# A change to a kernel

A Trainium2 kernel in raw Bass. Each change is traced through the code before it is run; then its result is given, and at the end why.

## The kernel

This version passes the check below. Parts that the changes do not touch are left out, as marked.

~~~python
# ... lines 1 to 4 stand in the diff
F32 = mybir.dt.float32
I32 = mybir.dt.int32
I16 = mybir.dt.int16
BF16 = mybir.dt.bfloat16
ALU = mybir.AluOpType
ACT = mybir.ActivationFunctionType
AX = mybir.AxisListType
NB, SQ, D, SK = 32, 32, 256, 257
NH, DH = 16, 16
P = 128
NT = NB * SQ // P
BT = P // SQ
KT = D // P
NG = NH // 4
FF = 768
FT = FF // P
QB = 32
NE, FE = 8, 352
FCH = [(0, 128), (128, 128), (256, 96)]
T_ALL = NT * P
MB = (2 * T_ALL - NE) // P + NE
# ... lines 26 to 28 left out
LN_EPS = 1e-5
C_ID, C_HEADQ, C_HEAD, C_ROW, C_EQ, C_CAUSAL, C_SLOPE, C_EXP8, C_LAST, C_HALF, C_ONES, C_QUARTER, C_HEAD8, C_PAIR, C_SEL = (
    0, 128, 256, 260, 264, 296, 328, 332, 340, 356, 372, 404, 408, 416, 418)
C_END = 482
E_BELOW, E_ONES, E_IOTA, E_TRI, E_K128, E_J128, E_J, E_TOK, E_TILE, E_DUMMY = (
# ... lines 34 to 39 stand in the diff
    eng.wait_ge(sem, value)
def alone(eng, sem):
    eng.sem_inc(sem, 1)
class Steps:
    def __init__(self, sem):
        self.sem, self.base, self.n = sem, 0, 0
    def enter(self, i, first, per):
        self.start, self.per, self.first = self.base + self.n, per, first
# ... lines 48 to 51 left out
    def done(self, ins):
# ... lines 53 to 57 left out
    def link(self, eng, ins):
        eng.wait_ge(self.sem, self.done(ins))
class Uses:
    def __init__(self, order):
        self.index, self.first = {}, {}
        for n, (kind, t, b) in enumerate(order):
            self.index[kind, t, b] = n + 1
    def filled(self, kind, t, b):
# ... lines 66 to 71 stand in the diff
            return where.enter_context(nc.sbuf_tensor(name, shape, dt))
        def sem(name):
            return ctx.enter_context(nc.semaphore(name))
        psum = ctx.enter_context(nc.psum_tensor("psum", [P, 8, 512], F32))
        bank = [psum[:, i, :] for i in range(8)]
        cst = sb("cst", [P, C_END])
# ... lines 78 to 106 stand in the diff
        run(lambda s: experts(nc, a, sb, s, bank, c, x, w, loaded, ex, stored, out))
class Consts:
    def __init__(self, cst):
        self.ident = cst[:, C_ID:C_ID + P]
        self.headq = cst[:, C_HEADQ:C_HEADQ + P]
        self.head = cst[:, C_HEAD:C_HEAD + 4]
        self.row = cst[:, C_ROW:C_ROW + 4]
        self.eq = cst[:, C_EQ:C_EQ + SQ]
        self.causal = cst[:, C_CAUSAL:C_CAUSAL + SQ]
        self.slope = cst[:, C_SLOPE:C_SLOPE + NG]
        self.exp8 = cst[:, C_EXP8:C_EXP8 + 8]
        self.last = cst[0:16, C_LAST:C_LAST + 16]
        self.half = cst[:, C_HALF:C_HALF + 16]
        self.head8 = cst[:, C_HEAD8:C_HEAD8 + 8]
        self.quarter = cst[:, C_QUARTER:C_QUARTER + 4]
        self.ones = cst[:, C_ONES:C_ONES + SQ]
        self.sel = cst[:, C_SEL:C_SEL + 64]
        self.pair = cst[:, C_PAIR:C_PAIR + 2]
class ContextTiles:
    def __init__(self, sb, sem):
        self.turned = [sb(f"near_turned{i}", [P, BT, KT, SK]) for i in range(2)]
        self.rows = [sb(f"near_rows{i}", [P, BT, 2, D]) for i in range(2)]
        self.turned_loaded = [sem(f"turned_loaded{i}") for i in range(4)]
        self.rows_loaded = [sem(f"rows_loaded{i}") for i in range(4)]
class ExpertTiles:
    def __init__(self, sb, ready):
        self.w1, self.w2 = sb("ex_w1", [P, NE, KT, 2 * FE]), sb("ex_w2", [P, NE, len(FCH), D])
        self.cst = sb("ex_cst", [P, E_END])
        self.cst_loaded, self.w1_loaded, self.w2_loaded = ready
        cst = self.cst
        self.below = cst[:, E_BELOW:E_BELOW + P]
        self.ones = cst[:, E_ONES:E_ONES + P]
        self.iota = cst[:, E_IOTA:E_IOTA + P]
        self.tri = cst[:, E_TRI:E_TRI + NE * NE].rearrange("p (e f) -> p e f", e=NE)
        self.k128 = cst[:, E_K128:E_K128 + 8]
        self.j128 = cst[:, E_J128:E_J128 + MB + 1]
        self.j = cst[:, E_J:E_J + MB]
        self.tok = cst[:, E_TOK:E_TOK + 1]
        self.tile = cst[:, E_TILE:E_TILE + NT]
        self.dummy = cst[:, E_DUMMY:E_DUMMY + 1]
# ... lines 147 to 151 left out
             "protos", "fus", "fus_b"),
    "router": ("router",),
# ... lines 154 to 160 stand in the diff
        PER = NBLK // (BT * (NT - 2))
        N = NT * BT
# ... lines 163 to 176 left out
        prob = [sb(f"prob{i}", [P, NG, SK]) for i in range(2)]
        mx, negm = sb("mx", [P, BT, NG]), sb("negm", [P, BT, NG])
        esum, rden = [sb(f"esum{i}", [P, BT, NG]) for i in range(2)], sb("rden", [P, BT, NG])
        pT = [sb(f"pT{i}", [P, NG, 2, P]) for i in range(2)]
# ... lines 181 to 184 left out
        oT, xn, xT = sb("oT", [P, KT, P]), sb("xn", [P, D]), sb("xT", [P, KT, P])
        stat, mv, rstd = sb("stat", [P, 6]), sb("mv", [P, 2]), sb("rstd", [P, 1])
        veps = sb("veps", [P, 1])
# ... lines 188 to 191 left out
        st = Steps(sem("xa_dve_steps"))
# ... lines 193 to 195 left out
        v_full, v_done = sem("v_full"), sem("v_done")
        misc_full, misc_done = sem("misc_full"), sem("misc_done")
        s_full, s_done, qbd_ready = sem("s_full"), sem("s_done"), sem("qbd_ready")
        negm_ready, p_ready = sem("negm_ready"), sem("p_ready")
        pt_full, pt_done = sem("pt_full"), [sem("pt0_done"), sem("pt1_done")]
        pv_done, keys_read = sem("pv_done"), sem("keys_read")
        var_ready, rstd_ready, xn_ready = sem("var_ready"), sem("rstd_ready"), sem("xn_ready")
        dist_ready, bias_ready = sem("dist_ready"), sem("bias_ready")
        last_ready, rden_ready, oT_ready = sem("last_ready"), sem("rden_ready"), sem("oT_ready")
# ... lines 205 to 207 left out
        for t in range(NT + 1):
            for kind in [("xT", t + 1), ("q", t + 1)]:
                if t + 1 < NT:
                    uses[kind] = len(uses) + 1
# ... lines 212 to 218 stand in the diff
            @block.sync
            def _(sp):
                sp.dma_start(cst[:], a["cst"]).then_inc(cst_loaded, 16)
                sp.dma_start(x[:], a["x"]).then_inc(x_loaded, 16)
                for name in GROUPS["xattn"]:
                    sp.dma_start(w[name][:], a[name]).then_inc(loaded["xattn"], 16)
                sp.dma_start(last_T[:], a["ctx_last_T"]).then_inc(pos_loaded, 16)
# ... lines 226 to 246 left out
            def _(pool):
# ... lines 248 to 261 left out
                def quantise(i):
                    at = slice(i * PER, (i + 1) * PER)
# ... lines 264 to 270 left out
                for n in range(N):
# ... lines 272 to 279 left out
                        quantise(n - BT)
                    if n == FINAL:
# ... lines 282 to 288 stand in the diff
                def xT_copy(t):
                    act.wait_ge(misc_full, uses["xT", t])
                    nc.scalar.copy(xT[:], misc[:, 0:D].rearrange("p (k n) -> p k n", k=KT)).then_inc(misc_done, 1)
                def keys(n, m):
                    act.wait_ge(k_full[m], n + 1)
                    at_least(act, s_full, 4 * (n - 2) + 4)
                    nc.scalar.copy(kT[n % 2][:, m, :], kv[m][:, 0:SK]).then_inc(k_done[m], 1)
# ... lines 296 to 310 left out
                for n in range(N + 2):
# ... lines 312 to 324 left out
                    if n < N:
                        act.wait_ge(v_full, n + 1)
                        at_least(act, pv_done, n - BT + 1)
                        nc.scalar.copy(v[b][:], kv[0][:].rearrange("p (k n) -> p k n", k=2)).then_inc(v_done, 1)
                    exps(n - 1, 3)
                    if b == 1 and t + 1 < NT:
# ... lines 331 to 337 stand in the diff
                pe.wait_ge(cst_loaded, 16)
                def turn_x(t):
                    pe.wait_ge(xn_ready, t + 1)
                    pe.wait_ge(misc_done, uses["xT", t] - 1)
# ... lines 342 to 431 left out
                for n in range(N + 4):
# ... lines 433 to 454 left out
                    if n == N - 1:
                        pe.wait_ge(k_done[1], N)
                        ratio.pe_start(pe)
                        pe.wait_ge(v_done, N)
# ... lines 459 to 463 left out
                ratio.pe(pe, -1)
# ... lines 465 to 471 stand in the diff
                def norm_stats(t):
                    st.link(dve, nc.vector.bn_stats(stat[:], x[:, t, :]))
                    st.link(dve, nc.vector.bn_aggr(mv[:], stat[:]))
                    nc.vector.tensor_scalar(veps[:], mv[:, 1:2], LN_EPS, None, ALU.add).then_inc(var_ready, 1)
                def norm(t):
                    dve.wait_ge(rstd_ready, t + 1)
# ... lines 478 to 499 left out
                def spread_queries(t):
                    dve.wait_ge(misc_full, uses["q", t])
                    at_least(dve, s_full, 4 * BT * (t - 1))
                    for m in range(KT):
                        src = misc[:, P * m:P * m + P].rearrange("p (b q) -> p b q", b=BT)
# ... lines 505 to 578 left out
                for n in range(N + 3):
# ... lines 580 to 606 left out
                    if n in (FINAL, FINAL + 1):
                        ratio.norm_apply(dve, n - FINAL)
                    if n == N:
                        ratio.dve_row(dve)
# ... lines 611 to 618 stand in the diff
    return ins
def project_qk(nc, dst, weight, xT):
# ... lines 621 to 625 left out
def project_tokens(nc, dst, lhs_T, weight):
    n = weight.shape[1]
    for k in range(n):
        ins = nc.tensor.matmul(dst[:, 0:D], lhs_T[:, k, :], weight[:, k, :], start=(k == 0), stop=(k == n - 1))
    return ins
def spread_heads(eng, kbd, kT, head):
    src = kT[:].rearrange("p (b k) -> p b k", b=BT)
# ... lines 633 to 640 left out
def per_batch(nc, dst, left, right, col, first):
    for m in range(KT):
        for b in range(BT):
            for f in range(2):
                lo, at = 64 * f, col + P * m
# ... lines 646 to 654 left out
def weigh_values(nc, dst, pT, vbd, c):
    for i in range(NG):
        for pair in range(2):
            for two in range(2):
                rows, n = slice(64 * pair, 64 * pair + 64), 4 * i + 2 * two
                ins = nc.tensor.matmul(
                    dst[64 * two:64 * two + 64, pair, :].rearrange("p (b n) -> p b n", b=2)[:, :, 33 * i:33 * i + 33],
                    pT[rows, n:n + 2, :].rearrange("p h q -> p (h q)"),
                    vbd[rows, 2 * (2 * (i % 2) + i // 2) + two, :, :], start=(i == 0), stop=True,
                    skip_group_check=True)
    return ins
def turn_blocks(nc, pT, prob):
    return nc.vector.transpose(pT[:].rearrange("p n q -> p (n q)"), prob[:].rearrange("p n k -> p (n k)"))
def shares(src):
    return src[:].rearrange("p j (b n) -> p (j b) n", b=2)[:, :, 0:33 * NG].rearrange("p b (i n) -> p i b n", i=NG)
def own_heads(nc, o, src, rden):
    for h in range(4):
        own, at = slice(SQ * h, SQ * h + SQ), DH * (h % 2)
        ins = nc.vector.tensor_tensor(
            o[own, :].rearrange("p (b i d) -> p i b d", b=BT, i=NG),
            shares(src)[own, :, :, at:at + DH],
            rden[own, :].rearrange("p (i b) -> p i b", b=BT).unsqueeze(3).broadcast_to([SQ, NG, BT, DH]), ALU.mult)
# ... lines 677 to 691 left out
def there(u, count=NT):
    return not isinstance(u, int) or 0 <= u < count
class RatioAttention:
    def __init__(self, nc, sb, sem, psum, bank, c, x, w, loaded):
        xn, xT = [sb(f"xn{i}", [P, D]) for i in range(2)], [sb(f"xT{i}", [P, KT, P]) for i in range(3)]
        stat, mv = sb("stat", [P, 6]), [sb(f"mv{i}", [P, 2]) for i in range(2)]
        veps, rstd = [sb(f"veps{i}", [P, 1]) for i in range(2)], [sb(f"rstd{i}", [P, 1]) for i in range(2)]
# ... lines 699 to 701 left out
        kbd, k2bd = ([sb(f"{name}{i}", [P, KT, BT, 4, SQ]) for i in range(2)] for name in ("kbd", "k2bd"))
        v, vbd = sb("v", [P, D]), [sb(f"vbd{i}", [P, 2 * NG, 2, 33]) for i in range(2)]
        square, inverse, num, prob, pT = ([sb(f"{name}{i}", [P, NH, SQ]) for i in range(2)]
                                          for name in ("square", "inverse", "num", "prob", "pT"))
        mx, sums, rden = sb("mx", [P, NH]), sb("sums", [P, NG * BT]), sb("rden", [P, NG * BT])
        o_own, o, oT = sb("o_own", [P, D]), sb("o", [P, D]), [sb(f"oT{i}", [P, KT, P]) for i in range(2)]
        s_banks, x_bank, qk_bank, v_bank, o_banks, y_bank = psum[:, 0:2, :], *bank[4:7], psum[:, 2:4, :], bank[7]
        eps = sb("eps", [P, 1])
        st = Steps(sem("dve_steps"))
        consts_set, marked, row_full, row_ready = sem("consts_set"), sem("marked"), sem("row_full"), sem("row_ready")
        var_ready, rstd_ready, xn_ready = sem("var_ready"), sem("rstd_ready"), sem("xn_ready")
        xT_full, xT_done, qk_full, qk_done = sem("xT_full"), sem("xT_done"), sem("qk_full"), sem("qk_done")
        k_ready, kbd_ready, k2_ready = sem("k_ready"), sem("kbd_ready"), sem("k2_ready")
        v_full, v_done, vbd_ready = sem("v_full"), sem("v_done"), sem("vbd_ready")
        s_full, s_read, inverse_ready = sem("s_full"), sem("s_read"), sem("inverse_ready")
        den_ready, ratio_ready, masked_ready = sem("den_ready"), sem("ratio_ready"), sem("masked_ready")
        sub_ready, p_ready, pT_ready = sem("sub_ready"), sem("p_ready"), sem("pT_ready")
        o_full, o_read, o_ready, oT_ready = sem("o_full"), sem("o_read"), sem("o_ready"), sem("oT_ready")
        y_full, y_done, bias_added = sem("y_full"), sem("y_done"), sem("bias_added")
# ... lines 721 to 731 left out
        def pool_step(pool, u):
# ... lines 733 to 748 left out
            if there(u + 1):
                n = u + 1
                pool.wait_ge(s_read, n + 1)
                pool.wait_ge(inverse_ready, n + 1)
                at_least(pool, p_ready, n - 1)
                nc.gpsimd.tensor_tensor(num[n % 2][:], square[n % 2][:], inverse[n % 2][:], ALU.mult) \
                    .then_inc(ratio_ready, 1)
                pool.wait_ge(ratio_ready, n + 1)
# ... lines 757 to 773 stand in the diff
                at_least(act, v_full, n - 2)
                nc.scalar.copy(xT[n % 3][:], x_bank[:, 0:D].rearrange("p (k t) -> p k t", k=KT)) \
                    .then_inc(xT_done, 1)
            if there(u + 1):
                act.wait_ge(kbd_ready, u + 2)
                nc.scalar.activation(k2bd[(u + 1) % 2][:], kbd[(u + 1) % 2][:], ACT.Square).then_inc(k2_ready, 1)
            if there(u + 2):
# ... lines 781 to 783 left out
                for m in range(KT):
                    at = P * (KT + m)
# ... lines 786 to 789 left out
                for m in range(KT):
                    at = P * m
                    nc.scalar.activation(q2T[n % 2][:, m, :], qk_bank[:, at:at + P], ACT.Square,
                                         bias=w["ra_bqk"][:, m:m + 1])
                    ins = nc.scalar.activation(qm2T[n % 2][:, m, :], qk_bank[:, at:at + P], ACT.Identity,
# ... lines 795 to 803 stand in the diff
                at_least(act, ratio_ready, n - 1)
                nc.scalar.activation(in_banks(inverse[n % 2]), s_banks[:, :, D:2 * D], ACT.Identity, bias=eps[:]) \
                    .then_inc(den_ready, 1)
                nc.scalar.activation(in_banks(square[n % 2]), s_banks[:, :, 0:D], ACT.Square, scale=0.5) \
                    .then_inc(s_read, 1)
                act.wait_ge(v_full, n + 1)
                at_least(act, vbd_ready, n)
                nc.scalar.copy(v[:], v_bank[:, 0:D]).then_inc(v_done, 1)
        def pe_start(pe):
            pe.wait_ge(loaded["ratio"], 16 * len(GROUPS["ratio"]))
            pe.wait_ge(consts_set, 1)
            for k in range(KT):
# ... lines 816 to 821 stand in the diff
                pe.wait_ge(xn_ready, n + 1)
                at_least(pe, xT_done, n)
                turn_tokens(nc, x_bank, xn[n % 2], c).then_inc(xT_full, 1)
            if there(u + 2):
                n = u + 2
                pe.wait_ge(xT_done, n + 1)
# ... lines 828 to 830 left out
            if there(u + 1):
                n = u + 1
                pe.wait_ge(kbd_ready, n + 1)
                pe.wait_ge(qk_done, n + 1)
# ... lines 835 to 839 left out
                per_batch(nc, s_banks, ones, heads_apart(k2bd[n % 2]), D, False).then_inc(s_full, 1)
# ... lines 841 to 855 stand in the diff
            at_least(dve, xn_ready, n - 1)
            st.link(dve, nc.vector.bn_aggr(mv[i][:], stat[:]))
            nc.vector.tensor_scalar(veps[i][:], mv[i][:, 1:2], LN_EPS, None, ALU.add).then_inc(var_ready, 1)
        def norm_apply(dve, n):
            i = n % 2
            dve.wait_ge(rstd_ready, n + 1)
# ... lines 862 to 864 left out
        def features(dve, n):
# ... lines 866 to 875 left out
        def off_maximum(dve, n):
# ... lines 877 to 879 left out
            nc.vector.tensor_tensor(here[:], here[:], mx[:].unsqueeze(2).broadcast_to(flat), ALU.subtract) \
                .then_inc(sub_ready, 1)
        def dve_start(dve):
            dve.wait_ge(loaded["ratio"], 16 * len(GROUPS["ratio"]))
            st.done(nc.vector.memset(eps[:], 1e-6))
            st.done(nc.vector.tensor_copy(wide[:], w["ra_bv"][:].broadcast_to([P, KT, P])))
            st.link(dve, nc.vector.tensor_scalar(bq2[:], w["ra_bqk"][:, 0:KT], -2.0, None, ALU.mult))
            dve.sem_inc(consts_set, 1)
# ... lines 888 to 903 stand in the diff
                norm_apply(dve, u + 4)
            if there(u):
                dve.wait_ge(p_ready, u + 1)
                at_least(dve, o_full, u - 1)
                turn_blocks(nc, pT[u % 2], prob[u % 2]).then_inc(pT_ready, 1)
            if there(u + 1):
                n = u + 1
                dve.wait_ge(den_ready, n + 1)
                nc.vector.reciprocal(inverse[n % 2][:], inverse[n % 2][:]).then_inc(inverse_ready, 1)
# ... lines 913 to 919 stand in the diff
        def fsem(name):
            return sem("ff_" + name)
# ... lines 922 to 929 stand in the diff
        scale, inv, share = sb("scale", [P, 5]), sb("inv", [P, 5]), sb("share", [P, 5])
# ... lines 931 to 935 left out
        st = Steps(fsem("dve_steps"))
        act_steps = Steps(fsem("act_steps"))
        wt_full, wt_done = fsem("wt_full"), fsem("wt_done")
        veps_ready, rstd_ready = fsem("veps_ready"), fsem("rstd_ready")
        top_ready, top_turned = fsem("top_ready"), fsem("top_turned")
        most_ready, topall_full = fsem("most_ready"), fsem("topall_full")
        x_normed, x_1, xn_ready, xT_full, xT_done = (fsem("x_normed"), fsem("x_1"), fsem("xn_ready"), fsem("xT_full"),
                                                     fsem("xT_done"))
# ... lines 944 to 946 left out
        sig_used, h_1, o_1, o_ready, y_full = (fsem("sig_used"), fsem("h_1"), fsem("o_1"), fsem("o_ready"),
                                                 fsem("y_full"))
        def integers(piece):
            return piece.bitcast(I16).rearrange("p (n two) -> p n two", two=2)[:, :, 0]
        def piece_of(n):
# ... lines 952 to 958 stand in the diff
            i = n - 6
            return copy(w_down_T[:].rearrange("p f (o q) -> p (f o) q", q=P)[:, 4 * i:4 * i + 4, :], src)
# ... lines 961 to 966 stand in the diff
                for t in range(2):
                    sp.dma_start(cx.turned[t][:], a["ctx_T_tiles"][t]).then_inc(cx.turned_loaded[t], 16)
                    sp.dma_start(cx.rows[t][:], a["ctx_tiles"][t]).then_inc(cx.rows_loaded[t], 16)
            @block.gpsimd
# ... lines 971 to 978 stand in the diff
                    return nc.scalar.activation(piece, piece, ACT.Identity, bias=round_by[:], scale=inv[:, i:i + 1])
                def evict(n):
                    act.wait_ge(gu_full, n + 1)
# ... lines 982 to 990 stand in the diff
                    to_integers(xn[:, 2 * i:2 * i + 2, :], X).then_inc(x_1, 1)
                for i in range(NT // 2):
                    act.wait_ge(xT_full, i + 1)
                    src = bank[i % 2][:].rearrange("p (j k t) -> p j k t", j=2, k=KT)
                    for j in range(2):
                        at = P * (2 * i + j)
# ... lines 997 to 1018 left out
                for q in range(4):
                    for m in range(FT):
                        to_integers(gate[:, m, T // 4 * q:T // 4 * (q + 1)], O).then_inc(o_1, 1)
            @block.tensor
            def _(pe):
                def spread_top(i):
                    pe.wait_ge(top_ready, i + 1)
                    nc.tensor.transpose(turned_top, top[:, i:i + 1], c.ident).then_inc(top_turned, 1)
                    pe.wait_ge(most_ready, i + 1)
# ... lines 1028 to 1044 stand in the diff
                    pe.wait_ge(xn_ready, i + 1)
                    at_least(pe, xT_done, i - 1)
# ... lines 1047 to 1056 stand in the diff
                    for k in range(KT):
                        ins = nc.tensor.matmul(bank[2 + n % 6][:], wt[:, k, P * m:P * m + P],
                                               xT[:, k, 512 * h:512 * h + 512], start=(k == 0), stop=(k == KT - 1))
# ... lines 1060 to 1065 left out
                for t in range(NT):
                    for f in range(FT):
                        if t % (NT // 4) == 0:
                            pe.wait_ge(o_ready, FT * (4 * t // NT) + f + 1)
                        ins = nc.tensor.matmul(bank[t][:, 0:D], gate[:, f, P * t:P * t + P], w_down_T[:, f, :],
                                               start=(f == 0), stop=(f == FT - 1))
# ... lines 1072 to 1089 stand in the diff
                def top_of(i, n):
                    nc.vector.tensor_reduce(top[:, i:i + 1], peak[:, i, 0:n], AX.X, ALU.max).then_inc(top_ready, 1)
                def most_of(i):
                    dve.wait_ge(top_turned, i + 1)
                    nc.vector.tensor_reduce(most[0:1, i:i + 1], turned_top, AX.X, ALU.max).then_inc(most_ready, 1)
# ... lines 1095 to 1097 left out
                def scales(i, unit_of=None):
# ... lines 1099 to 1101 left out
                    else:
# ... lines 1103 to 1110 stand in the diff
                for i in range(NT // 2):
                    dve.wait_ge(x_1, i + 1)
                    piece = xn[:, 2 * i:2 * i + 2, :]
# ... lines 1114 to 1175 left out
        def sb(name, shape, dt=F32):
            return sb_("cx_" + name, shape, dt, own)
# ... lines 1178 to 1180 left out
        FIRST = -4
        xn, xT = [sb(f"xn{i}", [P, D]) for i in range(2)], [sb(f"xT{i}", [P, KT, P]) for i in range(2)]
        stat, mv = sb("stat", [P, 6]), [sb(f"mv{i}", [P, 2]) for i in range(2)]
        veps, rstd = [sb(f"veps{i}", [P, 1]) for i in range(2)], [sb(f"rstd{i}", [P, 1]) for i in range(2)]
        far = [sb(f"far{i}", [P, BT, KT, SK]) for i in range(2)], [sb(f"far_rows{i}", [P, BT, 2, D]) for i in range(2)]
        ctxT, rows = cx.turned + far[0], cx.rows + far[1]
        last = sb("last", [P, NT, D])
# ... lines 1188 to 1191 left out
        prob, esum = [sb(f"prob{i}", [P, SK]) for i in range(2)], [sb(f"esum{i}", [P, 1]) for i in range(2)]
        rden = [sb(f"rden{i}", [P, 1]) for i in range(2)]
        pT, mix, mixT = sb("pT", [P, 2, P]), sb("mix", [P, D]), sb("mixT", [P, KT, P])
        x_bank, k_bank, s_bank, p_bank, a_bank, m_bank, y_bank, c_bank = bank[0:8]
        st = Steps(csem("dve_steps"))
# ... lines 1197 to 1200 left out
        var_ready, rstd_ready, xn_ready = csem("var_ready"), csem("rstd_ready"), csem("xn_ready")
        xT_full, xT_done, k_full, k_done = csem("xT_full"), csem("xT_done"), csem("k_full"), csem("k_done")
        s_full, nb_ready, e_ready = csem("s_full"), csem("nb_ready"), csem("e_ready")
        p_full, p_done, a_full, mix_ready = csem("p_full"), csem("p_done"), csem("a_full"), csem("mix_ready")
        m_full, m_done, y_full, y_done = csem("m_full"), csem("m_done"), csem("y_full"), csem("y_done")
        bias_added = csem("bias_added")
# ... lines 1207 to 1403 left out
        def sb(name, shape, dt=F32):
            return sb_("sg_" + name, shape, dt, own)
# ... lines 1406 to 1409 left out
        xn, xT = [sb(f"xn{i}", [P, D]) for i in range(2)], sb("xT", [P, NT, KT, P])
        stat, mv = sb("stat", [P, 6]), [sb(f"mv{i}", [P, 2]) for i in range(2)]
        veps, rstd = [sb(f"veps{i}", [P, 1]) for i in range(2)], [sb(f"rstd{i}", [P, 1]) for i in range(2)]
        qT, kT = [sb(f"qT{i}", [P, KT, P]) for i in range(2)], sb("kT", [P, KT, P])
        kbd = [sb(f"kbd{i}", [P, KT, BT, 4, SQ]) for i in range(2)]
        v, vbd = sb("v", [P, D]), [sb(f"vbd{i}", [P, 2 * NG, 2, 33]) for i in range(2)]
        score, prob = [sb(f"score{i}", [P, NH, SQ]) for i in range(2)], [sb(f"prob{i}", [P, NH, SQ]) for i in range(2)]
        pT, mx = [sb(f"pT{i}", [P, NH, SQ]) for i in range(2)], sb("mx", [P, NH])
        o_own, sums, rden = sb("o_own", [P, D]), sb("sums", [P, NG * BT]), sb("rden", [P, NG * BT])
        o, oT = sb("o", [P, D]), [[sb(f"oT{s}{i}", [P, KT, P]) for i in range(2)] for s in range(2)]
        yT = sb("yT", [P, KT, P])
        lmax, first, chosen = sb("lmax", [P, 1]), sb("first", [P, NE]), sb("chosen", [P, 1])
# ... lines 1422 to 1426 left out
        s_banks, qk_bank, o_banks = psum[:, 0:2, :], bank[3], psum[:, 5:7, :]
        f_bank, v_bank, y_bank = bank[2], bank[4], bank[7]
# ... lines 1429 to 1432 left out
        st = Steps(gsem("dve_steps"))
        var_ready, rstd_ready, xn_ready = gsem("var_ready"), gsem("rstd_ready"), gsem("xn_ready")
# ... lines 1435 to 1438 left out
        y_full, y_ready, short_ready = gsem("y_full"), gsem("y_ready"), gsem("short_ready")
        hot_ready, same_ready = gsem("hot_ready"), gsem("same_ready")
        qk_full, k_ready, q_ready, kbd_ready = gsem("qk_full"), gsem("k_ready"), gsem("q_ready"), gsem("kbd_ready")
        vbd_ready, s_full, s_read, sub_ready = gsem("vbd_ready"), gsem("s_full"), gsem("s_read"), gsem("sub_ready")
        p_ready, pT_ready = gsem("p_ready"), gsem("pT_ready")
        o_full, o_read, o_ready, oT_ready = gsem("o_full"), gsem("o_read"), gsem("o_ready"), gsem("oT_ready")
        bias_added = gsem("bias_added")
# ... lines 1446 to 1745 left out
        def sb(name, shape, dt=F32):
            return sb_("ex_" + name, shape, dt, own)
# ... lines 1748 to 1845 left out
                def turned(j):
                    act.wait_ge(rT_full, j + 1)
                    at_least(act, up_full, j - 1)
                    nc.scalar.copy(rT[j % 2][:], rT_bank[j % 2][:, 0:D]
                                   .rearrange("p (k t) -> p k t", k=KT)).then_inc(rT_done, 1)
# ... lines 1851 to 2043 left out
                def turned(j):
                    dve.wait_ge(gT_full, j + 1)
                    at_least(dve, o_full, j - 1)
                    nc.vector.tensor_copy(gT[j % 2][:, 0:2, :], gT_bank[j % 2][:, 0:2 * P]
                                          .rearrange("p (i t) -> p i t", i=2))
                    nc.vector.tensor_copy(gT[j % 2][0:FE - 2 * P, 2, :], gT_bank[j % 2][0:FE - 2 * P, 2 * P:3 * P]) \
                        .then_inc(gT_done, 1)
# ... lines 2051 to 2164 left out
~~~

## The check

Each version is built for the chip and then run in the instruction-level simulator with its race detector on. The run must end, and the outputs must be finite and agree with the reference within bounds. A version can fail by a data race, a semaphore race, a deadlock, NaN or inf, wrong values, a read of memory that it has not written, or a refusal by the build. The simulator fills memory that was never written with NaN and refuses most reads of bytes that still belong to an earlier tile.

## Change 1, to the kernel above

~~~diff
--- before.py
+++ after.py
@@ -1,4 +1,5 @@
 from contextlib import ExitStack
+import math
 import numpy as np
 import concourse.bass as bass
 from concourse import mybir
@@ -34,6 +35,9 @@
     0, 128, 256, 384, 448, 456, 480, 504, 505, 513)
 E_END = 514
 NBLK = 3 * KT * FF // QB
+IN_LATE = ("square", "inverse", "num", "prob", "pT", "kbd")
+RATIO_OWN = 7600
+SPLIT = NT - 2
 def at_least(eng, sem, value):
     if isinstance(value, int) and value <= 0:
         return
@@ -66,6 +70,17 @@
         if isinstance(t, int):
             return self.index[kind, t, b]
         return self.index[kind, 2, b] + (t - 2) * (self.index[kind, 3, b] - self.index[kind, 2, b])
+class Region:
+    def __init__(self, tensor):
+        self.tensor, self.at = tensor, 0
+    def take(self, shape):
+        n = math.prod(shape[1:])
+        piece = self.tensor[:, self.at:self.at + n]
+        self.at += n
+        names = "abcdef"[0:len(shape) - 1]
+        return piece.rearrange("p (" + " ".join(names) + ") -> p " + " ".join(names), **dict(zip(names, shape[1:])))
+def floats(shapes):
+    return sum(math.prod(shape[1:]) for shape in shapes)
 def build(nc, a, out):
     with ExitStack() as ctx:
         def sb(name, shape, dt=F32, where=ctx):
@@ -78,29 +93,39 @@
         x = sb("x", [P, NT, D])
         w = {}
         wn = sb("wn", [P, NBLK, QB])
-        till_ratio = ctx.enter_context(ExitStack())
-        for name in EARLY:
-            w[name] = sb("w_" + name, [P] + list(a[name].shape[1:]), F32, till_ratio)
+        late_shapes = [[P] + list(a[name].shape[1:]) for name in LATE]
+        late = sb("late", [P, floats(late_shapes)])
+        weights = Region(late)
+        for name, shape in zip(LATE, late_shapes):
+            w[name] = weights.take(shape)
+        till_context = ctx.enter_context(ExitStack())
+        early_shapes = [[P] + list(a[name].shape[1:]) for name in EARLY]
+        shared = sb("shared", [P, floats(early_shapes) + RATIO_OWN], F32, till_context)
+        early = Region(shared)
+        for name, shape in zip(EARLY, early_shapes):
+            w[name] = early.take(shape)
         c = Consts(cst)
         ex_loaded = [sem(f"ex_loaded{n}") for n in range(3)]
         loaded = {name: sem("loaded_" + name) for name in GROUPS}
         x_loaded, stored = sem("x_loaded"), sem("stored")
-        def run(phase):
+        def run(*phases):
             own = []
             def phase_sem(name):
                 own.append(nc.alloc_semaphore(name=name))
                 return own[-1]
-            phase(phase_sem)
+            for phase in phases:
+                phase(phase_sem)
             nc.clear_and_free_semaphores(own)
             nc.all_engine_barrier()
-        run(lambda s: distance_attention(nc, a, sb, s, psum, bank, c, cst, x, w, loaded, x_loaded, wn))
-        till_ratio.close()
-        for name in LATE:
-            w[name] = sb("w_" + name, [P] + list(a[name].shape[1:]))
-        till_context = ctx.enter_context(ExitStack())
-        cx = ContextTiles(lambda name, shape: sb(name, shape, F32, till_context), sem)
-        run(lambda s: quantised_ffn(nc, a, sb, s, bank, c, x, w, loaded, wn, cx))
-        run(lambda s: context_attention(nc, a, sb, s, bank, c, x, w, loaded, cx))
+        def attentions(s):
+            ratio.append(distance_attention(nc, a, sb, s, psum, bank, c, cst, x, w, loaded, x_loaded, wn, Region(late),
+                                            early))
+        def ffn(s):
+            cx.append(ContextTiles(lambda name, shape: sb(name, shape, F32, till_context), sem))
+            quantised_ffn(nc, a, sb, s, bank, c, x, w, loaded, wn, cx[0], ratio[0], Region(shared))
+        ratio, cx = [], []
+        run(attentions, ffn)
+        run(lambda s: context_attention(nc, a, sb, s, bank, c, x, w, loaded, cx[0]))
         till_context.close()
         ex = ExpertTiles(sb, ex_loaded)
         run(lambda s: segment_attention(nc, a, sb, s, psum, bank, c, x, w, loaded, ex))
@@ -154,7 +179,7 @@
 }
 EARLY = GROUPS["xattn"] + GROUPS["ratio"]
 LATE = GROUPS["cross"] + GROUPS["segs"] + GROUPS["router"]
-def distance_attention(nc, a, sb_, sem, psum, bank, c, cst, x, w, loaded, x_loaded, wn):
+def distance_attention(nc, a, sb_, sem, psum, bank, c, cst, x, w, loaded, x_loaded, wn, late, early):
     with ExitStack() as own:
         def sb(name, shape, dt=F32):
             return sb_(name, shape, dt, own)
@@ -212,7 +237,7 @@
             for kind in [("spread", t - 1), ("out", t - 1)]:
                 if t > 0:
                     uses[kind] = len(uses) + 1
-        ratio = RatioAttention(nc, lambda name, shape, dt=F32: sb("ra_" + name, shape, dt),
+        ratio = RatioAttention(nc, lambda name, shape: (late if name[0:-1] in IN_LATE else early).take(shape),
                                lambda name: sem("ra_" + name), psum, bank, c, x, w, loaded)
         FINAL = N - BT
         with nc.Block() as block:
@@ -282,7 +307,7 @@
                         ratio.pool_start(pool)
                     if n in (FINAL, FINAL + 1):
                         ratio.root(pool, n - FINAL)
-                for u in range(-2, NT + 1):
+                for u in range(-2, SPLIT + 1):
                     ratio.pool(pool, u)
             @block.scalar
             def _(act):
@@ -331,7 +356,7 @@
                         xT_copy(t + 1)
                     if n >= N:
                         ratio.act(act, n - N - 3)
-                for u in range(-1, NT + 1):
+                for u in range(-1, SPLIT + 1):
                     ratio.act(act, u)
             @block.tensor
             def _(pe):
@@ -465,7 +490,7 @@
                 output(NT - 1)
                 ratio.pe(pe, 0)
                 pe.wait_ge(misc_done, uses["out", NT - 1])
-                for u in range(1, NT + 1):
+                for u in range(1, SPLIT + 1):
                     ratio.pe(pe, u)
             @block.vector
             def _(dve):
@@ -611,8 +636,9 @@
                         ratio.dve(dve, -2)
                 ratio.dve(dve, -1)
                 add_output(NT - 1)
-                for u in range(0, NT + 2):
+                for u in range(0, SPLIT + 1):
                     ratio.dve(dve, u)
+        return ratio
 def turn_tokens(nc, dst, src, c):
     for k in range(KT):
         ins = nc.tensor.transpose(dst[:, P * k:P * k + P], src[:, P * k:P * k + P], c.ident)
@@ -757,17 +783,22 @@
                 nc.gpsimd.tensor_tensor(num[n % 2][:], num[n % 2][:],
                                         c.causal.unsqueeze(1).broadcast_to([P, NH, SQ]), ALU.add) \
                     .then_inc(masked_ready, 1)
+        def act_own(act, n):
+            act.wait_ge(o_full, n + 1)
+            at_least(act, o_ready, n)
+            nc.scalar.copy(sums[:].rearrange("p (i b) -> p i b", b=BT), shares(o_banks)[:, :, :, 32])
+            for h in range(4):
+                mine, at = slice(SQ * h, SQ * h + SQ), DH * (h % 2)
+                ins = nc.scalar.copy(o_own[mine, :].rearrange("p (b i d) -> p i b d", b=BT, i=NG),
+                                     shares(o_banks)[mine, :, :, at:at + DH])
+            ins.then_inc(o_read, 1)
+        def act_exp(act, u):
+            act.wait_ge(sub_ready, u + 1)
+            at_least(act, pT_ready, u - 1)
+            nc.scalar.activation(prob[u % 2][:], num[u % 2][:], ACT.Exp).then_inc(p_ready, 1)
         def act_step(act, u):
             if there(u - 1):
-                n = u - 1
-                act.wait_ge(o_full, n + 1)
-                at_least(act, o_ready, n)
-                nc.scalar.copy(sums[:].rearrange("p (i b) -> p i b", b=BT), shares(o_banks)[:, :, :, 32])
-                for h in range(4):
-                    mine, at = slice(SQ * h, SQ * h + SQ), DH * (h % 2)
-                    ins = nc.scalar.copy(o_own[mine, :].rearrange("p (b i d) -> p i b d", b=BT, i=NG),
-                                         shares(o_banks)[mine, :, :, at:at + DH])
-                ins.then_inc(o_read, 1)
+                act_own(act, u - 1)
             if there(u + 3):
                 n = u + 3
                 act.wait_ge(xT_full, n + 1)
@@ -795,9 +826,7 @@
                                                bias=bq2[:, m:m + 1], scale=-2.0)
                 ins.then_inc(qk_done, 1)
             if there(u):
-                act.wait_ge(sub_ready, u + 1)
-                at_least(act, pT_ready, u - 1)
-                nc.scalar.activation(prob[u % 2][:], num[u % 2][:], ACT.Exp).then_inc(p_ready, 1)
+                act_exp(act, u)
             if there(u + 1):
                 n = u + 1
                 act.wait_ge(s_full, n + 1)
@@ -816,6 +845,15 @@
                 ins = nc.tensor.matmul(qk_bank[:, 0:D], wide[:, k, :], w["ra_o"][:, k, :], start=(k == 0),
                                        stop=(k == KT - 1))
             ins.then_inc(row_full, 1)
+        def pe_output(pe, n):
+            pe.wait_ge(oT_ready, n + 1)
+            at_least(pe, y_done, n)
+            project_tokens(nc, y_bank, oT[n % 2], w["ra_o"]).then_inc(y_full, 1)
+        def pe_values(pe, u):
+            pe.wait_ge(pT_ready, u + 1)
+            pe.wait_ge(vbd_ready, u + 1)
+            at_least(pe, o_read, u)
+            weigh_values(nc, o_banks, pT[u % 2], vbd[u % 2], c).then_inc(o_full, 1)
         def pe_step(pe, u):
             if there(u + 3):
                 n = u + 3
@@ -841,15 +879,9 @@
                 at_least(pe, v_done, n)
                 project_tokens(nc, v_bank, xT[n % 3], w["ra_qkv"][:, :, 2 * D:3 * D]).then_inc(v_full, 1)
             if there(u - 1):
-                n = u - 1
-                pe.wait_ge(oT_ready, n + 1)
-                at_least(pe, y_done, n)
-                project_tokens(nc, y_bank, oT[n % 2], w["ra_o"]).then_inc(y_full, 1)
+                pe_output(pe, u - 1)
             if there(u):
-                pe.wait_ge(pT_ready, u + 1)
-                pe.wait_ge(vbd_ready, u + 1)
-                at_least(pe, o_read, u)
-                weigh_values(nc, o_banks, pT[u % 2], vbd[u % 2], c).then_inc(o_full, 1)
+                pe_values(pe, u)
         def norm_stats(dve, n):
             i = n % 2
             st.link(dve, nc.vector.bn_stats(stat[:], x[:, n, :]))
@@ -888,16 +920,17 @@
         def dve_row(dve):
             dve.wait_ge(row_full, 1)
             nc.vector.tensor_tensor(row[:], qk_bank[:, 0:D], w["ra_bo"][:], ALU.add).then_inc(row_ready, 1)
+        def dve_output(dve, n):
+            dve.wait_ge(y_full, n + 1)
+            dve.wait_ge(bias_added, n + 1)
+            nc.vector.tensor_tensor(x[:, n, :], y_bank[:, 0:D], x[:, n, :], ALU.add).then_inc(y_done, 1)
         def dve_step(dve, u):
             if there(u + 4):
                 norm_stats(dve, u + 4)
             if there(u - 1):
                 features(dve, u - 1)
             if there(u - 2):
-                n = u - 2
-                dve.wait_ge(y_full, n + 1)
-                dve.wait_ge(bias_added, n + 1)
-                nc.vector.tensor_tensor(x[:, n, :], y_bank[:, 0:D], x[:, n, :], ALU.add).then_inc(y_done, 1)
+                dve_output(dve, u - 2)
             if there(u):
                 off_maximum(dve, u)
             if there(u + 4):
@@ -913,7 +946,10 @@
         self.root, self.norm_stats, self.norm_apply = root, norm_stats, norm_apply
         self.pool_start, self.pe_start, self.dve_start, self.dve_row = pool_start, pe_start, dve_start, dve_row
         self.pool, self.act, self.pe, self.dve = pool_step, act_step, pe_step, dve_step
-def quantised_ffn(nc, a, sb_, sem, bank, c, x, w, loaded, wn, cx):
+        self.act_own, self.act_exp, self.pe_output, self.pe_values = act_own, act_exp, pe_output, pe_values
+        self.dve_features, self.dve_output = features, dve_output
+        self.xT_done, self.qk_done, self.v_done, self.s_read, self.o_full = xT_done, qk_done, v_done, s_read, o_full
+def quantised_ffn(nc, a, sb_, sem, bank, c, x, w, loaded, wn, cx, ratio, shared):
     with ExitStack() as own:
         def sb(name, shape, dt=F32):
             return sb_("ff_" + name, shape, dt, own)
@@ -922,8 +958,10 @@
         T = NT * P
         stats, mv = sb("stats", [P, NT, 6]), sb("mv", [P, NT, 2])
         veps, rstd = sb("veps", [P, NT]), sb("rstd", [P, NT])
-        xn, xT = sb("xn", [P, NT, D]), sb("xT", [P, KT, T])
-        gate, up = sb("gate", [P, FT, T]), sb("up", [P, FT, T])
+        xn, xT = sb("xn", [P, NT, D]), shared.take([P, KT, T])
+        gate, up = shared.take([P, FT, T]), sb("up", [P, FT, T])
+        FIRST = NT - 2
+        RING = [bank[i] for i in (4, 5, 6, 0, 1)]
         sig = xn[:].rearrange("p (i t) d -> p i (t d)", i=2)
         X, G, U, H, O = range(5)
         peak, top, most = sb("peak", [P, 5, 2 * FT]), sb("top", [P, 5]), sb("most", [1, 5])
@@ -952,7 +990,7 @@
             n %= 2 * FT
             return n // 2, n % 2
         def turned(copy, n):
-            src = bank[2 + n % 6][:].rearrange("p (j o) -> p j o", j=4)
+            src = RING[n % len(RING)].rearrange("p (j o) -> p j o", j=4)
             if n < 6:
                 dst = (w_gate_T, w_up_T)[n // 3]
                 return copy(dst[:].rearrange("p k (o q) -> p (k o) q", q=P)[:, 4 * (n % 3):4 * (n % 3) + 4, :], src)
@@ -961,6 +999,7 @@
         with nc.Block() as block:
             @block.sync
             def _(sp):
+                sp.wait_ge(ratio.o_full, NT)
                 for g in ("cross", "segs", "router"):
                     for name in GROUPS[g]:
                         sp.dma_start(w[name][:], a[name]).then_inc(loaded[g], 16)
@@ -971,8 +1010,10 @@
             def _(pool):
                 nc.gpsimd.memset(round_by[:], ROUND).then_inc(consts_set, 1)
                 nc.gpsimd.memset(ones[:], 1.0).then_inc(consts_set, 1)
-                pool.wait_ge(veps_ready, 1)
-                nc.gpsimd.tensor_tensor(rstd[:], veps[:], c.half[:, 0:NT], ALU.pow).then_inc(rstd_ready, 1)
+                ratio.pool(pool, NT - 1)
+                for i, at in enumerate((slice(0, FIRST), slice(FIRST, NT))):
+                    pool.wait_ge(veps_ready, i + 1)
+                    nc.gpsimd.tensor_tensor(rstd[:, at], veps[:, at], c.half[:, at], ALU.pow).then_inc(rstd_ready, 1)
             @block.scalar
             def _(act):
                 def to_integers(piece, i):
@@ -982,9 +1023,15 @@
                     m, h = piece_of(n)
                     dst = (gate, up)[n // (2 * FT)]
                     nc.scalar.copy(dst[:, m, 512 * h:512 * h + 512], bank[2 + n % 6][:]).then_inc(gu_done, 1)
-                for n in range(9):
-                    act.wait_ge(wt_full, n + 1)
-                    turned(nc.scalar.copy, n).then_inc(wt_done, 1)
+                def turned_weights(first, count):
+                    for n in range(first, first + count):
+                        act.wait_ge(wt_full, n + 1)
+                        turned(nc.scalar.copy, n).then_inc(wt_done, 1)
+                ratio.act_own(act, NT - 2)
+                turned_weights(0, 6)
+                ratio.act_exp(act, NT - 1)
+                ratio.act_own(act, NT - 1)
+                turned_weights(6, 3)
                 act.wait_ge(consts_set, 2)
                 act.wait_ge(scale_set[X], 1)
                 for i in range(NT // 2):
@@ -1028,17 +1075,26 @@
                     nc.tensor.matmul(topall, ones[0:1, :], most[0:1, i:i + 1], start=True, stop=True,
                                      skip_group_check=True).then_inc(topall_full, 1)
                 wgu = wn[:].rearrange("p (j b) q -> p j (b q)", j=3)
-                for n in range(9):
-                    at_least(pe, wt_done, n - 5)
-                    for j in range(4):
-                        if n < 6:
-                            i = 4 * (n % 3) + j
-                            src = wgu[:, n // 3, :].rearrange("p (o k q) -> p k o q", o=FT, k=KT)[:, i // FT, i % FT, :]
-                        else:
-                            i = 4 * (n - 6) + j
-                            src = wgu[:, 2, :].rearrange("p (o f q) -> p f o q", o=KT, f=FT)[:, i // KT, i % KT, :]
-                        ins = nc.tensor.transpose(bank[2 + n % 6][:, P * j:P * j + P], src, c.ident)
-                    ins.then_inc(wt_full, 1)
+                def turn_weights(first, count):
+                    for n in range(first, first + count):
+                        at_least(pe, wt_done, n - len(RING) + 1)
+                        for j in range(4):
+                            if n < 6:
+                                i = 4 * (n % 3) + j
+                                src = wgu[:, n // 3, :].rearrange("p (o k q) -> p k o q", o=FT, k=KT)[:, i // FT, i % FT, :]
+                            else:
+                                i = 4 * (n - 6) + j
+                                src = wgu[:, 2, :].rearrange("p (o f q) -> p f o q", o=KT, f=FT)[:, i // KT, i % KT, :]
+                            ins = nc.tensor.transpose(RING[n % len(RING)][:, P * j:P * j + P], src, c.ident)
+                        ins.then_inc(wt_full, 1)
+                for done in (ratio.xT_done, ratio.qk_done, ratio.v_done, ratio.s_read):
+                    pe.wait_ge(done, NT)
+                turn_weights(0, 6)
+                ratio.pe_output(pe, NT - 2)
+                ratio.pe_values(pe, NT - 1)
+                turn_weights(6, 3)
+                ratio.pe_output(pe, NT - 1)
+                pe.wait_ge(wt_done, 9)
                 pe.wait_ge(consts_set, 2)
                 spread_top(X)
                 for i in range(NT // 2):
@@ -1047,10 +1103,9 @@
                     for j in range(2):
                         ins = turn_tokens(nc, bank[i % 2][:, D * j:D * j + D], xn[:, 2 * i + j, :], c)
                     ins.then_inc(xT_full, 1)
-                pe.wait_ge(wt_done, 9)
                 for n in range(4 * FT):
-                    if n == 0:
-                        pe.wait_ge(xT_done, NT // 2)
+                    if n < 2:
+                        pe.wait_ge(xT_done, NT // 4 * (n + 1))
                     wt = (w_gate_T, w_up_T)[n // (2 * FT)]
                     m, h = piece_of(n)
                     at_least(pe, gu_done, n - 5)
@@ -1072,18 +1127,6 @@
                     ins.then_inc(y_full, 1)
             @block.vector
             def _(dve):
-                for t in range(NT):
-                    ins = nc.vector.bn_stats(stats[:, t, :], x[:, t, :])
-                st.link(dve, ins)
-                for t in range(NT):
-                    ins = nc.vector.bn_aggr(mv[:, t, :], stats[:, t, :])
-                st.link(dve, ins)
-                nc.vector.tensor_scalar(veps[:], mv[:, :, 1], LN_EPS, None, ALU.add).then_inc(veps_ready, 1)
-                dve.wait_ge(rstd_ready, 1)
-                for t in range(NT):
-                    ins = nc.vector.tensor_scalar(xn[:, t, :], x[:, t, :], mv[:, t, 0:1], rstd[:, t:t + 1],
-                                                  ALU.subtract, ALU.mult)
-                st.link(dve, ins)
                 def magnitude(i, n, piece):
                     return nc.vector.tensor_reduce(peak[:, i, n:n + 1], piece, AX.XY if len(piece.shape) == 3 else AX.X,
                                                    ALU.max, apply_absolute_value=True)
@@ -1103,8 +1146,35 @@
                         set_scale(i, share[:, i:i + 1])
                         st.link(dve, nc.vector.reciprocal(raw[:], scale[:, i:i + 1]))
                         nc.vector.tensor_tensor(inv[:, i:i + 1], raw[:], unit_of, ALU.mult).then_inc(scale_set[i], 1)
-                st.link(dve, magnitude(X, 0, xn[:]))
-                top_of(X, 1)
+                def stats_of(first, last):
+                    for t in range(first, last):
+                        ins = nc.vector.bn_stats(stats[:, t, :], x[:, t, :])
+                    st.link(dve, ins)
+                def variance(i, first, last):
+                    for t in range(first, last):
+                        ins = nc.vector.bn_aggr(mv[:, t, :], stats[:, t, :])
+                    st.link(dve, ins)
+                    nc.vector.tensor_scalar(veps[:, first:last], mv[:, first:last, 1], LN_EPS, None, ALU.add) \
+                        .then_inc(veps_ready, 1)
+                def normed(i, first, last):
+                    dve.wait_ge(rstd_ready, i + 1)
+                    for t in range(first, last):
+                        ins = nc.vector.tensor_scalar(xn[:, t, :], x[:, t, :], mv[:, t, 0:1], rstd[:, t:t + 1],
+                                                      ALU.subtract, ALU.mult)
+                    st.link(dve, ins)
+                ratio.dve(dve, NT - 1)
+                stats_of(0, FIRST)
+                variance(0, 0, FIRST)
+                ratio.dve_output(dve, NT - 2)
+                ratio.dve_features(dve, NT - 1)
+                normed(0, 0, FIRST)
+                ratio.dve_output(dve, NT - 1)
+                stats_of(FIRST, NT)
+                variance(1, FIRST, NT)
+                magnitude(X, 0, xn[:, 0:FIRST, :])
+                normed(1, FIRST, NT)
+                st.link(dve, magnitude(X, 1, xn[:, FIRST:NT, :]))
+                top_of(X, 2)
                 most_of(X)
                 scales(X)
                 dve.wait_ge(scale_set[X], 1)
~~~

### Trace

1. Hunks in order.
- Import of math; `IN_LATE`, `RATIO_OWN = 7600`, `SPLIT = NT - 2`, which is 6 since NT = 8.
- `Region`, `floats`: pieces cut from one SBUF tensor.
- `build`: tensors `late` and `shared`; `run(attentions, ffn)` clears semaphores once, after both phases.
- `distance_attention`: ratio buffers come from `late` or `early`; the loops of Pool, Act, PE and DVE end at u = 6; `ratio` is returned.
- `RatioAttention`: helpers `act_own`, `act_exp`, `pe_output`, `pe_values`, `dve_output` split out.
- `quantised_ffn`: `xT`, `gate` in `shared`; `RING` = banks 4, 5, 6, 0, 1; SP waits on `o_full`; Pool, Act, PE and DVE run the ratio tail; the norm is split 0..5 and 6..7 with `veps_ready` and `rstd_ready` counting to 2.

2. Do the late pieces fit? Five names × 2 × 16·32 = 5120 floats, plus `kbd` 2 × 1024 = 2048, make 7168. The LATE weight shapes are left out, so the capacity cannot be formed. For `RATIO_OWN`, the printed buffers outside `late` are: xn 512, xT 768, small ones 14, k2bd 2048, v 256, vbd 1056, mx/sums/rden 48, o_own and o 512, oT 512, eps 1. That is 5727. Lines 699 to 701 have 1873 floats left for the q, k, wide and row tiles. No overflow is shown.

3. Is the late area free when the weights arrive? `sp.wait_ge(ratio.o_full, NT)` needs 8. The eighth increment comes from `pe_values(7)`, which reads `pT[1]` after `pT_ready` 8. That follows the transpose of `prob[1]`, which follows `act_exp(7)` reading `num[1]`, which follows `sub_ready` 8. The `square`, `inverse` and `kbd` reads precede those scores. The chain closes for the printed accesses.

4. Is `shared` free for `xT` (0..2047) and `gate` (2048..8191)? Act writes `xT` after `scale_set[X]`, which DVE reaches after `dve_output(7)`. That waited for `y_full` 8, so `pe_output(7)` had read `oT` and `ra_o`, and for `bias_added` 8. `gate` is written later still, after `gu_full`. Closed.

5. Is every tail step executed once? Act steps 7 and 8 were own(6), exp(7), own(7): all present. PE steps 7 and 8 were output(6), values(7), output(7): present. DVE step 7 runs whole, giving features(6), output(5), off_maximum(7) and the transpose; then output(6), features(7), output(7) match steps 8 and 9. Pool runs 7, but formerly also ran 8. Lines 733 to 748 and the place of the `bias_added` increment are left out, so whether step 8 was empty cannot be decided.

6. Does the tail deadlock? `act_own(6)` needs `o_full` 7 and `o_ready` 6, both supplied by u = 6. PE's transpose n = 5 needs `wt_done` 1; Act supplies it after own(6). DVE step 7 needs `y_full` 6 (PE u = 6), `o_read` 7 and `p_ready` 8; Act reaches exp(7) after six evictions, all of which PE can fill. `pe_output(6)` needs features(6), which precedes the `p_ready` wait. `pe_values(7)` needs `pT_ready` 8 and `o_read` 7. `pe_output(7)` needs `y_done` 7 from `dve_output(6)`. The n = 8 transpose needs `wt_done` 4. No cycle among printed lines.

7. Do the banks collide? Before `turn_weights(0, 6)` PE waits for `xT_done`, `qk_done`, `v_done` and `s_read` at 8, covering banks 4, 5, 6, 0 and 1. With five slots, n = 5 reuses bank 4 after `wt_done` 1, as `n - len(RING) + 1` gives. The tail uses banks 2, 3 and 7. Token transposes into banks 0 and 1 follow `pe.wait_ge(wt_done, 9)`. Matmul n = 0 reads xT columns 0..511 after `xT_done` 2, n = 1 reads 512..1023 after 4. Closed.

8. Is the split norm ordered on DVE? The Trainium skill's VectorE page says the flush after an operation does not make a same-engine read-after-write safe; a semaphore is one remedy. The first half: `dve_output(5)` writes x[5] inside step 7, then DVE waits on `p_ready` 8, which depends on the later `sub_ready` increment of DVE. Vector instructions run in FIFO order, so x[5] is complete before `stats_of(0, 6)`. The write of x[6] is followed by `normed(0, 0, FIRST)`, whose last line `st.link(dve, ins)` waits for a later DVE instruction. That closes x[6].

9. What about x[7]? The lines are `ratio.dve_output(dve, NT - 1)`, then `stats_of(FIRST, NT)`. The first writes `x[:, 7, :]` with `.then_inc(y_done, 1)`. The second issues `bn_stats(stats[:, 6, :], x[:, 6, :])` and then `bn_stats(stats[:, 7, :], x[:, 7, :])`. Is there a wait between? The waits inside `dve_output` precede its write. `stats_of` links only after its loop. DVE never waits on `y_done` 8, and no link comes between. The read of x[7] is therefore unordered against its write except by issue order.

10. Does the one intervening `bn_stats` close it? The same page reports that one intervening Vector operation removed the stale read on silicon, so chip values may be right. That is an observation on timing and sets no semaphore order. The check defines a race by ordering. The surrounding code treats such reads as needing a wait: `norm_stats` links `bn_stats` before `bn_aggr`, and Pool waits on its own `ratio_ready` before updating `num`. The removed FFN prologue read x only in its own block, after the whole ratio tail was finished.

11. Remaining places. `normed(0)` is linked, and `variance(1, FIRST, NT)` with `magnitude(X, 0, xn[:, 0:FIRST, :])` follows it. `magnitude(X, 1, ...)` is linked before `top_of(X, 2)`, and in-order completion covers peak 0. Pool's two `rstd` slices wait for `veps_ready` 1 and 2. `c.half` has 16 columns, enough for 8. These close.

12. Weighing. Step 9 is present on every schedule: a write and a read of x[:, 7, :] on DVE with no semaphore between. The Pool step 8 question and the capacity of `late` rest on unseen lines. The forecast is a data race reported at the second `bn_stats` of the second half; the main doubt is whether the detector demands a semaphore with one instruction between the pair.

Verdict before the run: it fails with a data race (chance of passing: 27 in 100).

### Result

The version failed with a data race.

~~~text
RaceCondition: Single-core race (core 0)
READ(x) without proper synchronization with prior op WRITE(x) which is DVE instruction #744, but this READ is only synchronized with DVE instructions through #743.
Prior Instruction I-6008 : DVE TensorTensor wait:S[ra_bias_added]>=8 out=[dt.float32@x_set+1792:[[2048, 128], [1, 256]]] in=[dt.float32@psum_set+3584:[[4096, 128], [1, 256]], dt.float32@x_set+1792:[[2048, 128], [1, 256]]] op=AluOpType.add  update:S[ra_y_done]++1
Current Instruction I-6010 : DVE BNStats out=[dt.float32@ff_stats_set+42:[[48, 128], [1, 6]]] in=[dt.float32@x_set+1792:[[2048, 128], [1, 256]]]  update:S[ff_dve_steps]++1
~~~

## Trying a fix

Step 9 found this fault: I-6008, write #744 raising `ra_y_done`, is `dve_output(7)`, and I-6010 is the second `bn_stats` of `stats_of(FIRST, NT)`. Offset 1792 is 7 × 256, hence x[7]. DVE must wait for `y_done` 8; the link in `normed(0, 0, FIRST)` already covers x[6].

~~~diff
--- before.py
+++ after.py
@@ -950,4 +950,5 @@
         self.dve_features, self.dve_output = features, dve_output
         self.xT_done, self.qk_done, self.v_done, self.s_read, self.o_full = xT_done, qk_done, v_done, s_read, o_full
+        self.y_done = y_done
 def quantised_ffn(nc, a, sb_, sem, bank, c, x, w, loaded, wn, cx, ratio, shared):
     with ExitStack() as own:
@@ -1170,4 +1171,5 @@
                 normed(0, 0, FIRST)
                 ratio.dve_output(dve, NT - 1)
+                dve.wait_ge(ratio.y_done, NT)
                 stats_of(FIRST, NT)
                 variance(1, FIRST, NT)
~~~

`y_done` rises once per output, so its eighth increment is the completion of the x[7] write, and both phases share one clearing of semaphores. The wait stands after its own producer on DVE and adds no cycle. The write passed its own wait for `bias_added` 8, so Pool step 8 is no longer a likely hang. A later race in the second half of the norm, or in the reused space, could still have been hidden; the printed links speak against it. Chance of passing: 85 in 100.

The patched version passed the check.

The run confirms that waiting for `y_done` 8 closes the reported race, and that no further fault shows in the check; the patched version was not run on a chip. The patch cures the fault, since DVE now waits for completion of the x[7] write. It orders slightly more than the fault needs: the `bn_stats` of tile 6, which does not read x[7], waits too.

## Why change 1 failed

The deciding rule is the one the check applies: a same-engine read after write needs a wait that shows the writer's completion, such as one on its own increment, or an explicit drain. The VectorE page of the Trainium skill agrees that the flush after an operation does not make such a read safe. Before the change, the block end and `nc.all_engine_barrier()` in `run` stood between the last ratio add and the FFN statistics.

A chip was not run. One vector operation, the `bn_stats` of tile 6, stands between the pair, and the page reports that one intervening DVE operation removed the stale read in its measured cases. Harm on a chip is therefore unlikely, though that is a measurement on other instructions and no guarantee.

The trace in hindsight. The forecast was right. Step 9 decided it, step 10 rightly kept timing apart from semaphore order, and step 12 named the very `bn_stats` reported.

The doubt in step 12, whether the detector demands a semaphore despite one instruction between, is settled: it does. The patched version keeps the same Pool split and the same regions, so step 5's open question about Pool step 8 and step 2's about the capacity of `late` caused no failure in the check. Both had rested on left-out lines. The trace named no second fault.

To carry over. When two phases that a barrier kept apart are merged on one VectorE stream, check each buffer that the first writes and the second reads for a wait between the two that shows the write complete. A wait on a later VectorE compute instruction serves too, as the link in `normed(0, 0, FIRST)` does for x[6]; a compute instruction in between without such a wait does not satisfy this race detector.
